# A change to a kernel

A Trainium2 kernel in Tile for eight cores. Each change is traced through the code before it is run; then its result is given, and at the end why.

## The inputs

From the reference program:

~~~python
kernel_name = 'mk_decoder_preln_d1_seqx_r8_2ab441'
~~~

The reference program's inputs, by name, type and shape, before any split over the cores:

~~~text
x: bfloat16 [4, 256, 128]
ctx_1024: bfloat16 [4, 256, 128]
L0_attn_W_qkv: bfloat16 [3072, 128]
L0_attn_b_qkv: bfloat16 [3072]
L0_attn_W_o: bfloat16 [128, 1024]
L0_attn_b_o: bfloat16 [128]
L0_xattn_Wq: bfloat16 [128, 128]
L0_xattn_bq: bfloat16 [128]
L0_xattn_Wk: bfloat16 [128, 128]
L0_xattn_bk: bfloat16 [128]
L0_xattn_Wv: bfloat16 [128, 128]
L0_xattn_bv: bfloat16 [128]
L0_xattn_Wo: bfloat16 [128, 128]
L0_xattn_bo: bfloat16 [128]
L0_ffn_Wr: bfloat16 [128, 8]
L0_ffn_br: bfloat16 [8]
L0_ffn_W1: bfloat16 [8, 128, 512]
L0_ffn_b1: bfloat16 [8, 512]
L0_ffn_W2: bfloat16 [8, 512, 128]
L0_ffn_b2: bfloat16 [8, 128]
~~~

## The kernel

This version passes the check below.

~~~python
import concourse.tile as tile, concourse.bass as bass
from concourse import mybir
from concourse.replica_groups import get_cc_xor_peer_info
BF = mybir.dt.bfloat16
F32 = mybir.dt.float32
A = mybir.ActivationFunctionType
AX = mybir.AxisListType
ALU = mybir.AluOpType
EPS_RMS = 1.1920929e-07
EPS_LN = 1e-05
ET = mybir.EngineType
def input_shard_spec():
    return {
        "x": (("core_a", "core_b"), None, None),
        "ctx_1024": (("core_a", "core_b"), None, None),
        "L0_attn_W_qkv": ("hbm", None),
        "L0_attn_b_qkv": ("hbm",),
        "L0_attn_W_o": (None, "hbm"),
    }
def kernel(tc, ins, outs):
    nc = tc.nc
    out = outs[0]
    G = [list(range(8))]
    PE, DVE, ACT, POOL, SP = nc.tensor, nc.vector, nc.scalar, nc.gpsimd, nc.sync
    with tc.sbuf_pool(name="sb", bufs=1) as sb, tc.psum_pool(name="pp", bufs=7) as pp, tc.psum_pool(name="pw", bufs=1) as pw, \
            tc.manual_schedule(engines={ET.PE, ET.DVE, ET.Activation, ET.Pool, ET.SP}):
        def S(name, shape, dt=BF):
            return sb.tile(shape, dt, name=name)
        def bank():
            return pp.tile([128, 512], F32, name="bank")
        def bankb():
            return pp.tile([128, 1024], BF, name="bankb", tag="bank")
        def row(ap):
            return ap.rearrange("(o n) -> o n", o=1)
        def col(ap):
            return ap.rearrange("(p o) -> p o", o=1)
        xt = S("xt", [128, 2, 128])
        wqkv = S("wqkv", [128, 4, 3, 128])
        bq4 = S("bq4", [4, 128, 3])
        bqr = S("bqr", [1, 1536])
        ctx = S("ctx", [128, 2, 128])
        wo = S("wo", [128, 4, 128])
        xw = {n: S("x" + n, [128, 128]) for n in ("Wk", "Wv", "Wq", "Wo")}
        xbc = {n: S("x" + n, [128, 1]) for n in ("bq", "bk", "bv")}
        xbo = S("xbo", [1, 128])
        xo = S("xo", [128, 128])
        bo = S("bo", [128, 128])
        wr = S("wr", [128, 8])
        br = S("br", [1, 8])
        b1c = S("b1c", [128, 128])
        b2r = S("b2r", [1, 8, 128])
        w1 = S("w1", [128, 8, 512])
        w2 = S("w2", [128, 8, 4, 128])
        SP.dma_start(out=xt[:], in_=ins["x"][0].rearrange("(b p) d -> p b d", p=128))
        SP.dma_start(out=wqkv[:], in_=ins["L0_attn_W_qkv"].rearrange("(g p c) d -> p g c d", p=128, c=3))
        ACT.dma_start(out=bq4[:], in_=ins["L0_attn_b_qkv"].rearrange("(g p c) -> g p c", p=128, c=3))
        ACT.preload_act_table_set("natural_log_exp_and_others")
        SP.dma_start(out=ctx[:], in_=ins["ctx_1024"][0].rearrange("(b p) d -> p b d", p=128))
        SP.dma_start(out=xw["Wk"][:], in_=ins["L0_xattn_Wk"][:, :])
        SP.dma_start(out=bqr[:], in_=row(ins["L0_attn_b_qkv"]))
        SP.dma_start(out=xbc["bk"][:], in_=col(ins["L0_xattn_bk"]))
        SP.dma_start(out=wo[:], in_=ins["L0_attn_W_o"].rearrange("o (g p) -> o g p", p=128))
        SP.dma_start(out=xw["Wv"][:], in_=ins["L0_xattn_Wv"][:, :])
        SP.dma_start(out=b1c[:, 0:32].rearrange("p (e c) -> p e c", c=4), in_=ins["L0_ffn_b1"].rearrange("e (p c) -> p e c", c=4))
        pid = SP.partition_id()
        SP.dma_start(out=xo[:], in_=ins["x"][0, bass.ds(pid % 2 * 128, 128), :])
        SP.dma_start(out=bo[:], in_=ins["L0_attn_b_o"][:].partition_broadcast(128))
        SP.dma_start(out=xbc["bv"][:], in_=col(ins["L0_xattn_bv"]))
        SP.dma_start(out=xbo[:], in_=row(ins["L0_xattn_bo"]))
        SP.dma_start(out=xw["Wo"][:], in_=ins["L0_xattn_Wo"][:, :])
        SP.dma_start(out=xw["Wq"][:], in_=ins["L0_xattn_Wq"][:, :])
        SP.dma_start(out=xbc["bq"][:], in_=col(ins["L0_xattn_bq"]))
        SP.dma_start(out=b2r[:], in_=ins["L0_ffn_b2"].rearrange("(o e) h -> o e h", o=1))
        SP.dma_start(out=wr[:], in_=ins["L0_ffn_Wr"][:, :])
        SP.dma_start(out=br[:], in_=row(ins["L0_ffn_br"]))
        zb = S("zb", [128, 512])
        DVE.memset(zb[:], 0.0)
        scratch = pw.tile([128, 512], F32, name="scratch")
        def warm(n, cols=512):
            for _ in range(n):
                PE.matmul(scratch[:, 0:cols], lhsT=zb[:, 0:128], rhs=zb[:, 0:cols], start=True, stop=True)
        mk0 = S("mk0", [128, 2, 256])
        DVE.memset(mk0[:], 0.0)
        epsr = S("epsr", [128, 2], F32)
        POOL.memset(epsr[:, 0:1], EPS_RMS * EPS_LN)
        POOL.memset(epsr[:, 1:2], EPS_LN)
        idf = S("idf", [128, 128], F32)
        POOL.memset(idf[:], 0.0)
        POOL.affine_select(out=idf[:], in_=idf[:], compare_op=ALU.not_equal, fill=1.0, base=0, pattern=[[-1, 128]], channel_multiplier=1)
        idb = S("idb", [128, 128])
        POOL.affine_select(out=mk0[:, :, 0:128], in_=mk0[:, :, 0:128], compare_op=ALU.is_ge, fill=-1.0e30, base=0, pattern=[[0, 2], [1, 128]], channel_multiplier=-1)
        ones = S("ones", [1, 128])
        DVE.memset(ones[:], 1.0)
        onesf = S("onesf", [1, 128], F32)
        DVE.memset(onesf[:], 1.0)
        V9 = S("V9", [128, 2, 16, 9])
        DVE.memset(V9[:, :, :, 8:9], 1.0)
        DVE.tensor_copy(idb[:], idf[:])
        pidv = DVE.partition_id()
        POOL.dma_start(out=w1[:], in_=ins["L0_ffn_W1"].rearrange("e d h -> d e h"))
        POOL.dma_start(out=w2[:], in_=ins["L0_ffn_W2"].rearrange("e (p c) d -> p e c d", c=4))
        hm = S("hm", [128, 16], F32)
        POOL.memset(b1c[:, 32:128], 0.0)
        POOL.memset(hm[:], 1.0)
        POOL.affine_select(out=hm[:], in_=hm[:], compare_op=ALU.is_ge, fill=0.0, base=0, pattern=[[-8, 16]], channel_multiplier=1)
        POOL.affine_select(out=hm[:], in_=hm[:], compare_op=ALU.is_ge, fill=0.0, base=7, pattern=[[8, 16]], channel_multiplier=-1)
        hm4 = S("hm4", [128, 4], F32)
        bkf = S("bkf", [128, 1], F32)
        bqxf = S("bqxf", [128, 1], F32)
        POOL.tensor_copy(bkf[:], xbc["bk"][:])
        xb = S("xb", [128, 128], F32)
        POOL.tensor_add(xb[:], xo[:], bo[:])
        Wof = S("Wof", [128, 128], F32)
        wrf = S("wrf", [128, 8], F32)
        brf = S("brf", [1, 8], F32)
        POOL.tensor_copy(Wof[:], xw["Wo"][:])
        POOL.tensor_copy(bqxf[:], xbc["bq"][:])
        POOL.tensor_copy(wrf[:], wr[:])
        POOL.tensor_copy(brf[:], br[:])
        def rstd(mv, name, rms):
            r = S(name, list(mv.shape[:-1]) + [1], F32)
            ACT.activation(r[:], mv[..., 1:2], A.Ln, bias=epsr[:, 0:1] if rms else epsr[:, 1:2], scale=(1.0 + EPS_RMS) if rms else 1.0)
            ACT.activation(r[:], r[:], A.Exp, scale=-0.5)
            return r
        warm(2)
        st = S("st", [128, 2, 6], F32)
        mv = S("mv", [128, 2, 2], F32)
        for b in range(2):
            DVE.bn_stats(st[:, b, :], xt[:, b, :])
        for b in range(2):
            DVE.bn_aggr(mv[:, b, :], st[:, b, :])
        rs = rstd(mv, "rs", True)
        nt = S("nt", [128, 2, 128])
        for b in range(2):
            DVE.tensor_scalar(nt[:, b, :], xt[:, b, :], mv[:, b, 0:1], rs[:, b, :], op0=ALU.subtract, op1=ALU.mult)
        UH = [(0, 2), (1, 3), (4, 6), (5, 7), (0, 2, 4, 6), (1, 3, 5, 7)]
        UN = [256, 256, 256, 256, 128, 128]
        St = [None] * 6
        def smask(u):
            St[u] = bank()
            rhs = mk0[:].rearrange("p a b -> p (a b)") if u < 4 else mk0[:, 0:1, 0:128].to_broadcast([128, 4, 128])
            PE.matmul(St[u][:], lhsT=idb[:], rhs=rhs, start=True, stop=False)
        WT = [S(f"WT{c}", [128, 4, 128]) for c in range(3)]
        def wtrans(c):
            p = bankb()
            for g in range(4):
                PE.transpose(p[:, g * 128 : (g + 1) * 128], wqkv[:, g, c, :], idb[:])
            return p
        def flat(t):
            return t[:].rearrange("p a b -> p (a b)")
        qkp = {}
        qkT = {(c, i): S(f"qkT{c}{i}", [128, 2, 256]) for c in range(2) for i in range(2)}
        def qkfill(c, i):
            qkp[c, i] = bank()
            PE.matmul(qkp[c, i][:], lhsT=bq4[:, :, c], rhs=idb[0:4, 2 * i : 2 * i + 2].unsqueeze(2).to_broadcast([4, 2, 256]), start=True, stop=False)
        def proj(c, i):
            for a in range(2):
                PE.matmul(qkp[c, i][:, a * 256 : (a + 1) * 256], lhsT=WT[c][:, 2 * i + a, :], rhs=nT[:], start=False, stop=(a == 1))
        def qkevac(eng, c, i):
            if eng is ACT:
                ACT.copy(flat(qkT[c, i]), qkp[c, i][:])
            else:
                DVE.tensor_copy(flat(qkT[c, i]), qkp[c, i][:])
        def smm(ua, ub):
            for i in range(len(UH[ua])):
                for u in (ua, ub):
                    h, n = UH[u][i], UN[u]
                    g, r = h // 2, slice(64 * (h % 2), 64 * (h % 2) + 64)
                    kb = 0 if u < 4 else 1
                    PE.matmul(St[u][:, i * n : (i + 1) * n], lhsT=qkT[1, g // 2][r, g % 2, kb * 128 : (kb + 1) * 128], rhs=qkT[0, g // 2][r, g % 2, kb * 128 : 256],
                              start=False, stop=(i == len(UH[u]) - 1))
        Eu = [S(f"E{u}", [128, len(UH[u]), UN[u]]) for u in range(6)]
        den = [S(f"den{u}", [128, len(UH[u])], F32) for u in range(6)]
        vs = [S(f"vs{u}", [128, len(UH[u]), 64]) for u in range(6)]
        junk = S("junk", [128, 256])
        def sexp(u, acc):
            n = UN[u]
            if acc:
                for i in range(len(UH[u])):
                    ACT.activation(Eu[u][:, i, :], St[u][:, i * n : (i + 1) * n], A.Exp, accum_out=den[u][:, i : i + 1])
            else:
                ACT.activation(flat(Eu[u]), St[u][:], A.Exp)
        def ssum(u):
            for i in range(len(UH[u])):
                DVE.tensor_scalar(junk[:, 0 : UN[u]], Eu[u][:, i, :], 1.0, None, op0=ALU.mult, op1=ALU.add, accum_out=den[u][:, i : i + 1])
        pv = [None, None]
        def vscale(u):
            n = len(UH[u])
            h0 = UH[u][0]
            src = pv[0 if u < 4 else 1][:].rearrange("p (h d) -> p h d", d=64)[:, h0 : h0 + 2 * n - 1 : 2, :]
            rec = S(f"rec{u}", [128, n], F32)
            DVE.reciprocal(rec[:], den[u][:])
            DVE.tensor_tensor(vs[u][:], src, rec[:].unsqueeze(2).to_broadcast([128, n, 64]), op=ALU.mult)
        smask(0)
        smask(1)
        warm(2)
        qkfill(0, 0)
        pw0 = wtrans(0)
        ACT.copy(flat(WT[0]), pw0[:, 0:512])
        pw1 = wtrans(1)
        DVE.tensor_copy(flat(WT[1]), pw1[:, 0:512])
        pT = bankb()
        for b in range(2):
            PE.transpose(pT[:, b * 128 : (b + 1) * 128], nt[:, b, :], idb[:])
        qkfill(1, 0)
        nT = S("nT", [128, 256])
        ACT.copy(nT[:], pT[:, 0:256])
        pc = bankb()
        for b in range(2):
            PE.transpose(pc[:, b * 128 : (b + 1) * 128], ctx[:, b, :], idb[:])
        cT = S("cT", [128, 256])
        DVE.tensor_copy(cT[:], pc[:, 0:256])
        proj(0, 0)
        proj(1, 0)
        qkevac(ACT, 0, 0)
        qkevac(DVE, 1, 0)
        qkfill(0, 1)
        proj(0, 1)
        qkfill(1, 1)
        proj(1, 1)
        warm(1)
        smm(0, 1)
        sexp(0, True)
        sexp(1, True)
        qkevac(DVE, 0, 1)
        qkevac(DVE, 1, 1)
        pw2 = wtrans(2)
        DVE.tensor_copy(flat(WT[2]), pw2[:, 0:512])
        smask(2)
        smask(3)
        smm(2, 3)
        sexp(2, False)
        sexp(3, True)
        for kb in range(2):
            pv[kb] = bank()
            PE.matmul(pv[kb][:], lhsT=ones[:], rhs=bqr[:].rearrange("o (n c) -> o c n", c=3)[:, 2, :], start=True, stop=False)
            PE.matmul(pv[kb][:], lhsT=nT[:, kb * 128 : (kb + 1) * 128], rhs=flat(WT[2]), start=False, stop=True)
        smask(4)
        smask(5)
        smm(4, 5)
        sexp(4, True)
        sexp(5, True)
        vscale(0)
        vscale(1)
        pk = bank()
        PE.matmul(pk[:, 0:256], lhsT=xw["Wk"][:], rhs=cT[:], start=True, stop=True)
        kc = S("kc", [128, 256])
        DVE.tensor_scalar(kc[:], pk[:, 0:256], bkf[:], None, op0=ALU.add)
        ssum(2)
        vscale(2)
        vscale(3)
        pwo = bankb()
        for g in range(4):
            PE.transpose(pwo[:, g * 128 : (g + 1) * 128], wo[:, g, :], idb[:])
        WoT = S("WoT", [128, 4, 128])
        DVE.tensor_copy(flat(WoT), pwo[:, 0:512])
        DVE.reduce_sum(hm4[:], hm[:].rearrange("p (a j) -> p j a", j=4), axis=AX.X)
        KX = S("KX", [128, 4, 256])
        for j in range(4):
            DVE.tensor_scalar(KX[:, j, :], kc[:], hm4[:, j : j + 1], None, op0=ALU.mult)
        pz = [bank(), bank()]
        for u in range(2):
            PE.matmul(pz[u][:], lhsT=zb[0:1, 0:128], rhs=zb[0:1, :], start=True, stop=False)
        def zmm(h, kb):
            g = h // 2
            u = [i for i in range(6) if h in UH[i] and (i < 4) == (kb == 0)][0]
            i = UH[u].index(h)
            o = pz[g // 2][64 * (h % 2) : 64 * (h % 2) + 64, (g % 2) * 256 : (g % 2) * 256 + 256]
            if kb == 0:
                PE.matmul(o, lhsT=vs[u][:, i, :], rhs=Eu[u][:, i, :], start=False, stop=False)
            else:
                PE.matmul(o[:, 128:256], lhsT=vs[u][:, i, :], rhs=Eu[u][:, i, :], start=False, stop=(g % 2 == 1))
        for h in range(8):
            zmm(h, 0)
        pvv = bank()
        for b in range(2):
            PE.matmul(pvv[:, b * 128 : (b + 1) * 128], lhsT=cT[:, b * 128 : (b + 1) * 128], rhs=xw["Wv"][:], start=True, stop=True)
        pb1 = bankb()
        PE.transpose(pb1[:, 0:128], b1c[:], idb[:])
        b1T = S("b1T", [128, 128])
        warm(3)
        vscale(4)
        vscale(5)
        for h in range(8):
            zmm(h, 1)
        zT = [S(f"zT{g}", [128, 256]) for g in range(4)]
        for g in range(4):
            (DVE.tensor_copy if g % 2 == 0 else ACT.copy)(zT[g][:], pz[g // 2][:, (g % 2) * 256 : (g % 2) * 256 + 256])
        warm(2)
        po = [bank(), bank()]
        for g in range(4):
            for qb in range(2):
                PE.matmul(po[qb][:, 0:128], lhsT=zT[g][:, qb * 128 : (qb + 1) * 128], rhs=WoT[:, g, :], start=(g == 0), stop=(g == 3))
        part = S("part", [128, 2, 128], F32)
        DVE.tensor_copy(part[:, 0, :], po[0][:, 0:128])
        ACT.copy(part[:, 1, :], po[1][:, 0:128])
        recv = S("recv", [128, 128], F32)
        with tc.collective(replica_groups=G, shared_outs=[recv[:]], sems=1, stream="pair") as cc:
            (sem,) = cc.sems
            for arm in tc.SwitchCoreId([ET.Pool], n=128):
                pi = get_cc_xor_peer_info(arm.logical, 1, node_id_4=arm.node_id_4)
                cc.remote_dma(recv[:], part[:, 1 - arm.logical % 2, :], remote_sem=sem, pid=pi.peer_pid, routing_id=pi.peer_routing_id, dma_engine_mask=pi.peer_dma_mask)
                cnt = bin(pi.peer_dma_mask).count("1")
            cc.wait_inc(sem, cnt, acquire=[recv[:]])
        ACT.copy(b1T[:], pb1[:, 0:128])
        ACT.copy(V9[:, :, :, 0:8], pvv[:, 0:256].rearrange("p (b h d) -> p b h d", b=2, d=8))
        pcv = bank()
        PE.matmul(pcv[:, 0:128], lhsT=xbc["bv"][:].to_broadcast([128, 128]), rhs=xw["Wo"][:], start=True, stop=False)
        PE.matmul(pcv[:, 0:128], lhsT=ones[:], rhs=xbo[:], start=False, stop=True)
        warm(6)
        x2a = S("x2a", [128, 128], F32)
        DVE.tensor_add(x2a[:], part[:, bass.ds(pidv % 2, 1), :].rearrange("p a b -> p (a b)"), xb[:])
        x2 = S("x2", [128, 128], F32)
        DVE.tensor_add(x2[:], x2a[:], recv[:])
        def layernorm(xin, name, dt, fill=None):
            s6 = S(name + "s", [128, 6], F32)
            DVE.bn_stats(s6[:], xin[:])
            m2 = S(name + "m", [128, 2], F32)
            DVE.bn_aggr(m2[:], s6[:])
            r = rstd(m2, name + "r", False)
            if fill:
                fill()
            y = S(name, [128, 128], dt)
            DVE.tensor_scalar(y[:], xin[:], m2[:, 0:1], r[:], op0=ALU.subtract, op1=ALU.mult)
            return y
        x2c = S("x2c", [128, 128], F32)
        n2 = layernorm(x2, "n2", BF, lambda: DVE.tensor_add(x2c[:], pcv[:, 0:128], x2[:]))
        pt2 = bankb()
        PE.transpose(pt2[:, 0:128], n2[:], idb[:])
        n2T = S("n2T", [128, 128])
        DVE.tensor_copy(n2T[:], pt2[:, 0:128])
        warm(1)
        pq2 = bank()
        PE.matmul(pq2[:, 0:128], lhsT=xw["Wq"][:], rhs=n2T[:], start=True, stop=True)
        QT = S("QT", [128, 128])
        DVE.tensor_scalar(QT[:], pq2[:, 0:128], bqxf[:], None, op0=ALU.add)
        warm(1)
        E2 = {}
        pO = [None, None]
        On = S("On", [128, 2, 64], F32)
        r16 = S("r16", [128, 2, 8, 1], F32)
        OT = [S(f"OT{i}", [128, 128], F32) for i in range(2)]
        def s2(hf, kb):
            ps = [bank(), bank()]
            for j in range(4):
                for qd in range(2):
                    quad = hf * 2 + qd
                    r = slice(32 * quad, 32 * quad + 32)
                    PE.matmul(ps[qd][:, j * 128 : (j + 1) * 128], lhsT=KX[r, j, kb * 128 : (kb + 1) * 128], rhs=QT[r, :], start=True, stop=True, tile_position=(32 * quad, 0))
            for qd in range(2):
                e = E2[hf * 2 + qd, kb] = S(f"E2_{hf}{qd}{kb}", [128, 4, 128])
                ACT.activation(flat(e), ps[qd][:], A.Exp, scale=float(8.0**-0.5))
        def pv2(hf):
            pO[hf] = bank()
            for hh in range(8):
                for kb in range(2):
                    h = hf * 8 + hh
                    PE.matmul(pO[hf][:, hh * 9 : hh * 9 + 9], lhsT=E2[h // 4, kb][:, h % 4, :], rhs=V9[:, kb, h, :], start=(kb == 0), stop=(kb == 1))
            pOv = pO[hf][:, 0:72].rearrange("p (h d) -> p h d", d=9)
            DVE.reciprocal(r16[:, hf, :, :], pOv[:, :, 8:9])
            DVE.tensor_tensor(On[:, hf, :].rearrange("p (h d) -> p h d", d=8), pOv[:, :, 0:8], r16[:, hf, :, :].to_broadcast([128, 8, 8]), op=ALU.mult)
        def ot2(hf):
            pot = bank()
            r = slice(64 * hf, 64 * hf + 64)
            PE.transpose(pot[r, 0:128], On[:, hf, :], idf[:])
            DVE.tensor_copy(OT[hf][r, :], pot[r, 0:128])
        ph = [None] * 8
        def b1fill(e):
            ph[e] = bank()
            PE.matmul(ph[e][:], lhsT=b1T[:], rhs=idb[:, 4 * e : 4 * e + 4].unsqueeze(2).to_broadcast([128, 4, 128]), start=True, stop=False)
        s2(0, 0)
        s2(0, 1)
        warm(2)
        s2(1, 0)
        warm(1)
        pv2(0)
        s2(1, 1)
        ot2(0)
        px = bank()
        PE.matmul(px[:, 0:128], lhsT=OT[0][0:64, :], rhs=Wof[0:64, :], start=True, stop=False)
        warm(3)
        pv2(1)
        b1fill(0)
        b1fill(1)
        ot2(1)
        b1fill(2)
        PE.matmul(px[:, 0:128], lhsT=OT[1][64:128, :], rhs=Wof[64:128, :], start=False, stop=True)
        x3 = S("x3", [128, 128], F32)
        DVE.tensor_add(x3[:], px[:, 0:128], x2c[:])
        b1fill(3)
        warm(6)
        n3 = layernorm(x3, "n3", F32)
        pt3 = bank()
        PE.transpose(pt3[:, 0:128], n3[:], idf[:])
        n3T = S("n3T", [128, 128])
        ACT.copy(n3T[:], pt3[:, 0:128])
        n3Tf = S("n3Tf", [128, 128], F32)
        DVE.tensor_copy(n3Tf[:], pt3[:, 0:128])
        H = [S(f"H{e}", [128, 512]) for e in range(8)]
        def up(e):
            fill = ph[e] is not None
            if not fill:
                ph[e] = bank()
            for c in range(4):
                PE.matmul(ph[e][:, c * 128 : (c + 1) * 128], lhsT=w1[:, e, c::4], rhs=n3T[:], start=not fill, stop=(not fill or c == 3))
        def relu_act(e):
            ACT.activation(H[e][:], ph[e][:], A.Relu)
        def relu_dve(e):
            DVE.tensor_scalar(H[e][:], ph[e][:], 0.0, None, op0=ALU.max)
        accs = [x3]
        wn = S("wn", [128, 8], F32)
        yo = {}
        def down(e):
            yo[e] = bank()
            PE.matmul(yo[e][:, 0:128], lhsT=ones[:], rhs=b2r[:, e, :], start=True, stop=False)
            for c in range(4):
                PE.matmul(yo[e][:, 0:128], lhsT=H[e][:, c * 128 : (c + 1) * 128], rhs=w2[:, e, c, :], start=False, stop=(c == 3))
        def acc(e):
            nacc = S(f"acc{e}", [128, 128], F32 if len(accs) < 8 else BF)
            DVE.scalar_tensor_tensor(nacc[:], yo[e][:, 0:128], wn[:, e : e + 1], accs[-1][:], op0=ALU.mult, op1=ALU.add)
            accs.append(nacc)
        up(0)
        relu_act(0)
        psc = bank()
        PE.matmul(psc[:, 0:8], lhsT=onesf[:], rhs=brf[:], start=True, stop=False)
        PE.matmul(psc[:, 0:8], lhsT=n3Tf[:], rhs=wrf[:], start=False, stop=True)
        up(1)
        sc = S("sc", [128, 8], F32)
        DVE.tensor_copy(sc[:], psc[:, 0:8])
        top = S("top", [128, 8], F32)
        DVE.max(top[:], sc[:])
        ml = S("ml", [128, 1], F32)
        DVE.tensor_scalar(ml[:], top[:, 0:1], -1.0, None, op0=ALU.mult)
        relu_dve(1)
        ex = S("ex", [128, 8], F32)
        ACT.activation(ex[:], sc[:], A.Exp, bias=ml[:])
        up(2)
        relu_act(2)
        wgt = S("wgt", [128, 8], F32)
        ssm = S("ssm", [128, 1], F32)
        DVE.scalar_tensor_tensor(wgt[:], sc[:], top[:, 1:2], ex[:], op0=ALU.is_ge, op1=ALU.mult, accum_out=ssm[:])
        rsm = S("rsm", [128, 1], F32)
        DVE.reciprocal(rsm[:], ssm[:])
        DVE.tensor_scalar(wn[:], wgt[:], rsm[:], None, op0=ALU.mult)
        up(3)
        relu_act(3)
        down(0)
        acc(0)
        b1fill(4)
        up(4)
        relu_dve(4)
        down(1)
        b1fill(5)
        up(5)
        relu_act(5)
        acc(1)
        down(2)
        b1fill(6)
        up(6)
        relu_act(6)
        acc(2)
        down(3)
        b1fill(7)
        up(7)
        relu_act(7)
        acc(3)
        for e in range(4, 8):
            down(e)
            acc(e)
        every = S("every", [128, 8, 128])
        with tc.collective(replica_groups=G, shared_outs=[every[:]], sems=1) as cc:
            (sem,) = cc.sems
            inc = cc.remote_dma_broadcast_einops(every[:], accs[-1][:], remote_sem=sem, repeat="R p f -> S p R f")
            cc.wait_inc(sem, inc, acquire=[every[:]])
        SP.dma_start(out=out.rearrange("a (b p) d -> p (a b) d", p=128), in_=every[:])
~~~

## The check

Each version is built for the chip and then run in the instruction-level simulator with its race detector on. The run must end, and the outputs must be finite and agree with the reference within bounds. A version can fail by a data race, a semaphore race, a deadlock, NaN or inf, wrong values, a read of memory that it has not written, or a refusal by the build. The simulator fills memory that was never written with NaN and refuses most reads of bytes that still belong to an earlier tile. Tile gives a tile its slot at its first write; tiles of one tag take their slots in the order in which the code first writes them, while other ready work may be reordered; a deadlock over slots is found when the kernel is built.

## Change 1, to the kernel above

~~~diff
--- before.py
+++ after.py
@@ -9,6 +9,8 @@
 EPS_RMS = 1.1920929e-07
 EPS_LN = 1e-05
 ET = mybir.EngineType
+I32 = mybir.dt.int32
+DEN_LO, DEN_HI = 1.0e-25, 1.0e25
 def input_shard_spec():
     return {
         "x": (("core_a", "core_b"), None, None),
@@ -36,8 +38,7 @@
             return ap.rearrange("(p o) -> p o", o=1)
         xt = S("xt", [128, 2, 128])
         wqkv = S("wqkv", [128, 4, 3, 128])
-        bq4 = S("bq4", [4, 128, 3])
-        bqr = S("bqr", [1, 1536])
+        bq4 = S("bq4", [128, 128, 3])
         ctx = S("ctx", [128, 2, 128])
         wo = S("wo", [128, 4, 128])
         xw = {n: S("x" + n, [128, 128]) for n in ("Wk", "Wv", "Wq", "Wo")}
@@ -48,33 +49,35 @@
         wr = S("wr", [128, 8])
         br = S("br", [1, 8])
         b1c = S("b1c", [128, 128])
-        b2r = S("b2r", [1, 8, 128])
+        b2 = S("b2", [128, 128])
         w1 = S("w1", [128, 8, 512])
         w2 = S("w2", [128, 8, 4, 128])
+        zb = S("zb", [128, 512])
+        DVE.memset(zb[:], 0.0)
+        DVE.memset(bq4[:], 0.0)
+        POOL.memset(b2[:], 0.0)
+        POOL.memset(b1c[:, 32:128], 0.0)
         SP.dma_start(out=xt[:], in_=ins["x"][0].rearrange("(b p) d -> p b d", p=128))
         SP.dma_start(out=wqkv[:], in_=ins["L0_attn_W_qkv"].rearrange("(g p c) d -> p g c d", p=128, c=3))
-        ACT.dma_start(out=bq4[:], in_=ins["L0_attn_b_qkv"].rearrange("(g p c) -> g p c", p=128, c=3))
+        ACT.dma_start(out=bq4[0:4], in_=ins["L0_attn_b_qkv"].rearrange("(g p c) -> g p c", p=128, c=3))
         ACT.preload_act_table_set("natural_log_exp_and_others")
+        ACT.dma_start(out=xbc["bk"][:], in_=col(ins["L0_xattn_bk"]))
         SP.dma_start(out=ctx[:], in_=ins["ctx_1024"][0].rearrange("(b p) d -> p b d", p=128))
         SP.dma_start(out=xw["Wk"][:], in_=ins["L0_xattn_Wk"][:, :])
-        SP.dma_start(out=bqr[:], in_=row(ins["L0_attn_b_qkv"]))
-        SP.dma_start(out=xbc["bk"][:], in_=col(ins["L0_xattn_bk"]))
         SP.dma_start(out=wo[:], in_=ins["L0_attn_W_o"].rearrange("o (g p) -> o g p", p=128))
         SP.dma_start(out=xw["Wv"][:], in_=ins["L0_xattn_Wv"][:, :])
         SP.dma_start(out=b1c[:, 0:32].rearrange("p (e c) -> p e c", c=4), in_=ins["L0_ffn_b1"].rearrange("e (p c) -> p e c", c=4))
         pid = SP.partition_id()
-        SP.dma_start(out=xo[:], in_=ins["x"][0, bass.ds(pid % 2 * 128, 128), :])
+        SP.dma_start(out=xo[:], in_=ins["x"][0].rearrange("(p t) d -> p t d", t=2)[:, bass.ds(pid % 2, 1), :].rearrange("p t d -> p (t d)"))
         SP.dma_start(out=bo[:], in_=ins["L0_attn_b_o"][:].partition_broadcast(128))
         SP.dma_start(out=xbc["bv"][:], in_=col(ins["L0_xattn_bv"]))
         SP.dma_start(out=xbo[:], in_=row(ins["L0_xattn_bo"]))
         SP.dma_start(out=xw["Wo"][:], in_=ins["L0_xattn_Wo"][:, :])
         SP.dma_start(out=xw["Wq"][:], in_=ins["L0_xattn_Wq"][:, :])
         SP.dma_start(out=xbc["bq"][:], in_=col(ins["L0_xattn_bq"]))
-        SP.dma_start(out=b2r[:], in_=ins["L0_ffn_b2"].rearrange("(o e) h -> o e h", o=1))
+        SP.dma_start(out=b2[0:8, :], in_=ins["L0_ffn_b2"][:, :])
         SP.dma_start(out=wr[:], in_=ins["L0_ffn_Wr"][:, :])
         SP.dma_start(out=br[:], in_=row(ins["L0_ffn_br"]))
-        zb = S("zb", [128, 512])
-        DVE.memset(zb[:], 0.0)
         scratch = pw.tile([128, 512], F32, name="scratch")
         def warm(n, cols=512):
             for _ in range(n):
@@ -89,6 +92,8 @@
         POOL.affine_select(out=idf[:], in_=idf[:], compare_op=ALU.not_equal, fill=1.0, base=0, pattern=[[-1, 128]], channel_multiplier=1)
         idb = S("idb", [128, 128])
         POOL.affine_select(out=mk0[:, :, 0:128], in_=mk0[:, :, 0:128], compare_op=ALU.is_ge, fill=-1.0e30, base=0, pattern=[[0, 2], [1, 128]], channel_multiplier=-1)
+        onec = S("onec", [128, 1], F32)
+        DVE.memset(onec[:], 1.0)
         ones = S("ones", [1, 128])
         DVE.memset(ones[:], 1.0)
         onesf = S("onesf", [1, 128], F32)
@@ -97,10 +102,7 @@
         DVE.memset(V9[:, :, :, 8:9], 1.0)
         DVE.tensor_copy(idb[:], idf[:])
         pidv = DVE.partition_id()
-        POOL.dma_start(out=w1[:], in_=ins["L0_ffn_W1"].rearrange("e d h -> d e h"))
-        POOL.dma_start(out=w2[:], in_=ins["L0_ffn_W2"].rearrange("e (p c) d -> p e c d", c=4))
         hm = S("hm", [128, 16], F32)
-        POOL.memset(b1c[:, 32:128], 0.0)
         POOL.memset(hm[:], 1.0)
         POOL.affine_select(out=hm[:], in_=hm[:], compare_op=ALU.is_ge, fill=0.0, base=0, pattern=[[-8, 16]], channel_multiplier=1)
         POOL.affine_select(out=hm[:], in_=hm[:], compare_op=ALU.is_ge, fill=0.0, base=7, pattern=[[8, 16]], channel_multiplier=-1)
@@ -108,15 +110,29 @@
         bkf = S("bkf", [128, 1], F32)
         bqxf = S("bqxf", [128, 1], F32)
         POOL.tensor_copy(bkf[:], xbc["bk"][:])
+        POOL.dma_start(out=w1[:], in_=ins["L0_ffn_W1"].rearrange("e d h -> d e h"))
+        POOL.dma_start(out=w2[:], in_=ins["L0_ffn_W2"].rearrange("e (p c) d -> p e c d", c=4))
         xb = S("xb", [128, 128], F32)
         POOL.tensor_add(xb[:], xo[:], bo[:])
-        Wof = S("Wof", [128, 128], F32)
-        wrf = S("wrf", [128, 8], F32)
-        brf = S("brf", [1, 8], F32)
-        POOL.tensor_copy(Wof[:], xw["Wo"][:])
-        POOL.tensor_copy(bqxf[:], xbc["bq"][:])
-        POOL.tensor_copy(wrf[:], wr[:])
-        POOL.tensor_copy(brf[:], br[:])
+        def check_rows(d, name):
+            n = d.shape[-1]
+            c1 = S(name + "c", [128, n], F32)
+            c2 = S(name + "d", [128, n], F32)
+            cnt = S(name + "n", [128, 1], F32)
+            DVE.tensor_scalar(c1[:], d, DEN_LO, None, op0=ALU.is_ge)
+            DVE.scalar_tensor_tensor(c2[:], d, DEN_HI, c1[:], op0=ALU.is_le, op1=ALU.mult, accum_out=cnt[:])
+            return cnt
+        def check_sum(cnt):
+            p = bank()
+            PE.matmul(p[0:1, 0:1], lhsT=cnt[:], rhs=onec[:], start=True, stop=True)
+            return p
+        def check_flag(p, n, name):
+            fl = S(name, [1, 1], I32)
+            DVE.tensor_scalar(fl[:], p[0:1, 0:1], 128.0 * n - 0.5, None, op0=ALU.is_lt)
+            return fl
+        def load_flag(fl):
+            return nc.values_load(fl[0:1, 0:1], engines=(ET.Pool, ET.Activation, ET.PE, ET.DVE), min_val=0, max_val=1,
+                                  skip_runtime_bounds_check_because="the flag is the result of a comparison")
         def rstd(mv, name, rms):
             r = S(name, list(mv.shape[:-1]) + [1], F32)
             ACT.activation(r[:], mv[..., 1:2], A.Ln, bias=epsr[:, 0:1] if rms else epsr[:, 1:2], scale=(1.0 + EPS_RMS) if rms else 1.0)
@@ -152,7 +168,7 @@
         qkT = {(c, i): S(f"qkT{c}{i}", [128, 2, 256]) for c in range(2) for i in range(2)}
         def qkfill(c, i):
             qkp[c, i] = bank()
-            PE.matmul(qkp[c, i][:], lhsT=bq4[:, :, c], rhs=idb[0:4, 2 * i : 2 * i + 2].unsqueeze(2).to_broadcast([4, 2, 256]), start=True, stop=False)
+            PE.matmul(qkp[c, i][:], lhsT=bq4[:, :, c], rhs=idb[:, 2 * i : 2 * i + 2].unsqueeze(2).to_broadcast([128, 2, 256]), start=True, stop=False)
         def proj(c, i):
             for a in range(2):
                 PE.matmul(qkp[c, i][:, a * 256 : (a + 1) * 256], lhsT=WT[c][:, 2 * i + a, :], rhs=nT[:], start=False, stop=(a == 1))
@@ -161,137 +177,182 @@
                 ACT.copy(flat(qkT[c, i]), qkp[c, i][:])
             else:
                 DVE.tensor_copy(flat(qkT[c, i]), qkp[c, i][:])
-        def smm(ua, ub):
-            for i in range(len(UH[ua])):
-                for u in (ua, ub):
+        def smm(*us):
+            for i in range(len(UH[us[0]])):
+                for u in us:
                     h, n = UH[u][i], UN[u]
                     g, r = h // 2, slice(64 * (h % 2), 64 * (h % 2) + 64)
                     kb = 0 if u < 4 else 1
                     PE.matmul(St[u][:, i * n : (i + 1) * n], lhsT=qkT[1, g // 2][r, g % 2, kb * 128 : (kb + 1) * 128], rhs=qkT[0, g // 2][r, g % 2, kb * 128 : 256],
                               start=False, stop=(i == len(UH[u]) - 1))
         Eu = [S(f"E{u}", [128, len(UH[u]), UN[u]]) for u in range(6)]
-        den = [S(f"den{u}", [128, len(UH[u])], F32) for u in range(6)]
+        dens = S("dens", [128, 16], F32)
+        UO = [0, 2, 4, 6, 8, 12]
+        den = [dens[:, UO[u] : UO[u] + len(UH[u])] for u in range(6)]
         vs = [S(f"vs{u}", [128, len(UH[u]), 64]) for u in range(6)]
-        junk = S("junk", [128, 256])
         def sexp(u, acc):
             n = UN[u]
             if acc:
                 for i in range(len(UH[u])):
-                    ACT.activation(Eu[u][:, i, :], St[u][:, i * n : (i + 1) * n], A.Exp, accum_out=den[u][:, i : i + 1])
+                    ACT.activation(Eu[u][:, i, :], St[u][:, i * n : (i + 1) * n], A.Exp, accum_out=dens[:, UO[u] + i : UO[u] + i + 1])
             else:
                 ACT.activation(flat(Eu[u]), St[u][:], A.Exp)
-        def ssum(u):
-            for i in range(len(UH[u])):
-                DVE.tensor_scalar(junk[:, 0 : UN[u]], Eu[u][:, i, :], 1.0, None, op0=ALU.mult, op1=ALU.add, accum_out=den[u][:, i : i + 1])
         pv = [None, None]
+        rec = S("rec", [128, 16], F32)
+        def vrec(a, b):
+            DVE.reciprocal(rec[:, a:b], dens[:, a:b])
         def vscale(u):
             n = len(UH[u])
             h0 = UH[u][0]
             src = pv[0 if u < 4 else 1][:].rearrange("p (h d) -> p h d", d=64)[:, h0 : h0 + 2 * n - 1 : 2, :]
-            rec = S(f"rec{u}", [128, n], F32)
-            DVE.reciprocal(rec[:], den[u][:])
-            DVE.tensor_tensor(vs[u][:], src, rec[:].unsqueeze(2).to_broadcast([128, n, 64]), op=ALU.mult)
+            DVE.tensor_tensor(vs[u][:], src, rec[:, UO[u] : UO[u] + n].unsqueeze(2).to_broadcast([128, n, 64]), op=ALU.mult)
         smask(0)
         smask(1)
         warm(2)
-        qkfill(0, 0)
+        pw1 = wtrans(1)
+        DVE.tensor_copy(flat(WT[1]), pw1[:, 0:512])
         pw0 = wtrans(0)
         ACT.copy(flat(WT[0]), pw0[:, 0:512])
-        pw1 = wtrans(1)
-        DVE.tensor_copy(flat(WT[1]), pw1[:, 0:512])
         pT = bankb()
         for b in range(2):
             PE.transpose(pT[:, b * 128 : (b + 1) * 128], nt[:, b, :], idb[:])
         qkfill(1, 0)
+        qkfill(0, 0)
         nT = S("nT", [128, 256])
-        ACT.copy(nT[:], pT[:, 0:256])
+        DVE.tensor_copy(nT[:], pT[:, 0:256])
+        proj(1, 0)
+        proj(0, 0)
+        qkevac(ACT, 0, 0)
         pc = bankb()
         for b in range(2):
             PE.transpose(pc[:, b * 128 : (b + 1) * 128], ctx[:, b, :], idb[:])
         cT = S("cT", [128, 256])
         DVE.tensor_copy(cT[:], pc[:, 0:256])
-        proj(0, 0)
-        proj(1, 0)
-        qkevac(ACT, 0, 0)
         qkevac(DVE, 1, 0)
+        DVE.reduce_sum(hm4[:], hm[:].rearrange("p (a j) -> p j a", j=4), axis=AX.X)
         qkfill(0, 1)
         proj(0, 1)
         qkfill(1, 1)
         proj(1, 1)
-        warm(1)
         smm(0, 1)
         sexp(0, True)
         sexp(1, True)
+        pk = bank()
+        PE.matmul(pk[:, 0:256], lhsT=xw["Wk"][:], rhs=cT[:], start=True, stop=True)
         qkevac(DVE, 0, 1)
         qkevac(DVE, 1, 1)
         pw2 = wtrans(2)
         DVE.tensor_copy(flat(WT[2]), pw2[:, 0:512])
         smask(2)
         smask(3)
+        def pvmm(kb):
+            pv[kb] = bank()
+            for g in range(4):
+                PE.matmul(pv[kb][:, g * 128 : (g + 1) * 128], lhsT=idb[:, g : g + 1].to_broadcast([128, 128]), rhs=bq4[:, :, 2], start=(g == 0), stop=False)
+            PE.matmul(pv[kb][:], lhsT=nT[:, kb * 128 : (kb + 1) * 128], rhs=flat(WT[2]), start=False, stop=True)
         smm(2, 3)
         sexp(2, False)
         sexp(3, True)
-        for kb in range(2):
-            pv[kb] = bank()
-            PE.matmul(pv[kb][:], lhsT=ones[:], rhs=bqr[:].rearrange("o (n c) -> o c n", c=3)[:, 2, :], start=True, stop=False)
-            PE.matmul(pv[kb][:], lhsT=nT[:, kb * 128 : (kb + 1) * 128], rhs=flat(WT[2]), start=False, stop=True)
         smask(4)
         smask(5)
         smm(4, 5)
         sexp(4, True)
         sexp(5, True)
+        pvmm(0)
+        kc = S("kc", [128, 256])
+        DVE.tensor_scalar(kc[:], pk[:, 0:256], bkf[:], None, op0=ALU.add)
+        KX = S("KX", [128, 4, 256])
+        for j in range(4):
+            POOL.tensor_scalar(KX[:, j, :], kc[:], hm4[:, j : j + 1], None, op0=ALU.mult)
+        Wof = S("Wof", [128, 128], F32)
+        wrf = S("wrf", [128, 8], F32)
+        brf = S("brf", [1, 8], F32)
+        POOL.tensor_copy(Wof[:], xw["Wo"][:])
+        POOL.tensor_copy(bqxf[:], xbc["bq"][:])
+        POOL.tensor_copy(wrf[:], wr[:])
+        POOL.tensor_copy(brf[:], br[:])
+        b1f = S("b1f", [128, 32], F32)
+        POOL.tensor_copy(b1f[:], b1c[:, 0:32])
+        DVE.reduce_sum(dens[:, 4:6], Eu[2][:], axis=AX.X)
+        vrec(0, 8)
         vscale(0)
         vscale(1)
-        pk = bank()
-        PE.matmul(pk[:, 0:256], lhsT=xw["Wk"][:], rhs=cT[:], start=True, stop=True)
-        kc = S("kc", [128, 256])
-        DVE.tensor_scalar(kc[:], pk[:, 0:256], bkf[:], None, op0=ALU.add)
-        ssum(2)
         vscale(2)
         vscale(3)
+        pvmm(1)
         pwo = bankb()
         for g in range(4):
             PE.transpose(pwo[:, g * 128 : (g + 1) * 128], wo[:, g, :], idb[:])
         WoT = S("WoT", [128, 4, 128])
+        vrec(8, 12)
+        vscale(4)
         DVE.tensor_copy(flat(WoT), pwo[:, 0:512])
-        DVE.reduce_sum(hm4[:], hm[:].rearrange("p (a j) -> p j a", j=4), axis=AX.X)
-        KX = S("KX", [128, 4, 256])
-        for j in range(4):
-            DVE.tensor_scalar(KX[:, j, :], kc[:], hm4[:, j : j + 1], None, op0=ALU.mult)
-        pz = [bank(), bank()]
-        for u in range(2):
-            PE.matmul(pz[u][:], lhsT=zb[0:1, 0:128], rhs=zb[0:1, :], start=True, stop=False)
+        pz = [None] * 4
+        def zfill(g):
+            pz[g] = bank()
+            PE.matmul(pz[g][:, 0:256], lhsT=zb[:, 0:128], rhs=zb[:, 0:256], start=True, stop=False)
         def zmm(h, kb):
             g = h // 2
             u = [i for i in range(6) if h in UH[i] and (i < 4) == (kb == 0)][0]
             i = UH[u].index(h)
-            o = pz[g // 2][64 * (h % 2) : 64 * (h % 2) + 64, (g % 2) * 256 : (g % 2) * 256 + 256]
+            o = pz[g][64 * (h % 2) : 64 * (h % 2) + 64, 0:256]
             if kb == 0:
                 PE.matmul(o, lhsT=vs[u][:, i, :], rhs=Eu[u][:, i, :], start=False, stop=False)
             else:
-                PE.matmul(o[:, 128:256], lhsT=vs[u][:, i, :], rhs=Eu[u][:, i, :], start=False, stop=(g % 2 == 1))
-        for h in range(8):
+                PE.matmul(o[:, 128:256], lhsT=vs[u][:, i, :], rhs=Eu[u][:, i, :], start=False, stop=True)
+        for g in range(4):
+            zfill(g)
+        for h in range(4):
             zmm(h, 0)
-        pvv = bank()
-        for b in range(2):
-            PE.matmul(pvv[:, b * 128 : (b + 1) * 128], lhsT=cT[:, b * 128 : (b + 1) * 128], rhs=xw["Wv"][:], start=True, stop=True)
-        pb1 = bankb()
-        PE.transpose(pb1[:, 0:128], b1c[:], idb[:])
-        b1T = S("b1T", [128, 128])
-        warm(3)
-        vscale(4)
+        warm(1)
+        for h in range(4, 8):
+            zmm(h, 0)
+        warm(2)
+        for h in (0, 2, 4, 6):
+            zmm(h, 1)
+        vrec(12, 16)
         vscale(5)
-        for h in range(8):
+        cnt1 = check_rows(dens[:], "k1")
+        pf1 = check_sum(cnt1)
+        for h in (1, 3, 5, 7):
             zmm(h, 1)
         zT = [S(f"zT{g}", [128, 256]) for g in range(4)]
-        for g in range(4):
-            (DVE.tensor_copy if g % 2 == 0 else ACT.copy)(zT[g][:], pz[g // 2][:, (g % 2) * 256 : (g % 2) * 256 + 256])
-        warm(2)
-        po = [bank(), bank()]
-        for g in range(4):
+        part = S("part", [128, 2, 128], F32)
+        def zevac():
+            for g in range(4):
+                (DVE.tensor_copy if g % 2 == 0 else ACT.copy)(zT[g][:], pz[g][:, 0:256])
+        po = [None, None]
+        def oproj():
             for qb in range(2):
-                PE.matmul(po[qb][:, 0:128], lhsT=zT[g][:, qb * 128 : (qb + 1) * 128], rhs=WoT[:, g, :], start=(g == 0), stop=(g == 3))
-        part = S("part", [128, 2, 128], F32)
+                if po[qb] is None:
+                    po[qb] = bank()
+            for g in range(4):
+                for qb in range(2):
+                    PE.matmul(po[qb][:, 0:128], lhsT=zT[g][:, qb::2], rhs=WoT[:, g, :], start=(g == 0), stop=(g == 3))
+        fl1 = check_flag(pf1, 16, "fl1")
+        zevac()
+        rv1 = load_flag(fl1)
+        oproj()
+        with tc.If(rv1 > 0):
+            nm1 = S("nm1", [128, 16], F32)
+            for kb in range(2):
+                pvmm(kb)
+                for u in range(4) if kb == 0 else (4, 5):
+                    n, k = UN[u], len(UH[u])
+                    smask(u)
+                    smm(u)
+                    DVE.tensor_reduce(nm1[:, UO[u] : UO[u] + k], St[u][:].rearrange("p (h q) -> p h q", q=n), axis=AX.X, op=ALU.max, negate=True)
+                    for i in range(k):
+                        ACT.activation(Eu[u][:, i, :], St[u][:, i * n : (i + 1) * n], A.Exp, bias=nm1[:, UO[u] + i : UO[u] + i + 1], accum_out=dens[:, UO[u] + i : UO[u] + i + 1])
+                    vrec(UO[u], UO[u] + k)
+                    vscale(u)
+            for g in range(4):
+                zfill(g)
+            for kb in range(2):
+                for h in range(8):
+                    zmm(h, kb)
+            zevac()
+            oproj()
         DVE.tensor_copy(part[:, 0, :], po[0][:, 0:128])
         ACT.copy(part[:, 1, :], po[1][:, 0:128])
         recv = S("recv", [128, 128], F32)
@@ -302,6 +363,12 @@
                 cc.remote_dma(recv[:], part[:, 1 - arm.logical % 2, :], remote_sem=sem, pid=pi.peer_pid, routing_id=pi.peer_routing_id, dma_engine_mask=pi.peer_dma_mask)
                 cnt = bin(pi.peer_dma_mask).count("1")
             cc.wait_inc(sem, cnt, acquire=[recv[:]])
+        pvv = bank()
+        for b in range(2):
+            PE.matmul(pvv[:, b * 128 : (b + 1) * 128], lhsT=cT[:, b * 128 : (b + 1) * 128], rhs=xw["Wv"][:], start=True, stop=True)
+        pb1 = bankb()
+        PE.transpose(pb1[:, 0:128], b1c[:], idb[:])
+        b1T = S("b1T", [128, 128])
         ACT.copy(b1T[:], pb1[:, 0:128])
         ACT.copy(V9[:, :, :, 0:8], pvv[:, 0:256].rearrange("p (b h d) -> p b h d", b=2, d=8))
         pcv = bank()
@@ -312,7 +379,7 @@
         DVE.tensor_add(x2a[:], part[:, bass.ds(pidv % 2, 1), :].rearrange("p a b -> p (a b)"), xb[:])
         x2 = S("x2", [128, 128], F32)
         DVE.tensor_add(x2[:], x2a[:], recv[:])
-        def layernorm(xin, name, dt, fill=None):
+        def layernorm(xin, name, dt, fill=None, y=None):
             s6 = S(name + "s", [128, 6], F32)
             DVE.bn_stats(s6[:], xin[:])
             m2 = S(name + "m", [128, 2], F32)
@@ -320,7 +387,7 @@
             r = rstd(m2, name + "r", False)
             if fill:
                 fill()
-            y = S(name, [128, 128], dt)
+            y = y or S(name, [128, 128], dt)
             DVE.tensor_scalar(y[:], xin[:], m2[:, 0:1], r[:], op0=ALU.subtract, op1=ALU.mult)
             return y
         x2c = S("x2c", [128, 128], F32)
@@ -335,7 +402,7 @@
         QT = S("QT", [128, 128])
         DVE.tensor_scalar(QT[:], pq2[:, 0:128], bqxf[:], None, op0=ALU.add)
         warm(1)
-        E2 = {}
+        E2 = {(q, kb): S(f"E2_{q}{kb}", [128, 4, 128]) for q in range(4) for kb in range(2)}
         pO = [None, None]
         On = S("On", [128, 2, 64], F32)
         r16 = S("r16", [128, 2, 8, 1], F32)
@@ -348,10 +415,9 @@
                     r = slice(32 * quad, 32 * quad + 32)
                     PE.matmul(ps[qd][:, j * 128 : (j + 1) * 128], lhsT=KX[r, j, kb * 128 : (kb + 1) * 128], rhs=QT[r, :], start=True, stop=True, tile_position=(32 * quad, 0))
             for qd in range(2):
-                e = E2[hf * 2 + qd, kb] = S(f"E2_{hf}{qd}{kb}", [128, 4, 128])
-                ACT.activation(flat(e), ps[qd][:], A.Exp, scale=float(8.0**-0.5))
-        def pv2(hf):
-            pO[hf] = bank()
+                ACT.activation(flat(E2[hf * 2 + qd, kb]), ps[qd][:], A.Exp, scale=float(8.0**-0.5))
+        def pv2(hf, t=None):
+            pO[hf] = t or bank()
             for hh in range(8):
                 for kb in range(2):
                     h = hf * 8 + hh
@@ -359,8 +425,8 @@
             pOv = pO[hf][:, 0:72].rearrange("p (h d) -> p h d", d=9)
             DVE.reciprocal(r16[:, hf, :, :], pOv[:, :, 8:9])
             DVE.tensor_tensor(On[:, hf, :].rearrange("p (h d) -> p h d", d=8), pOv[:, :, 0:8], r16[:, hf, :, :].to_broadcast([128, 8, 8]), op=ALU.mult)
-        def ot2(hf):
-            pot = bank()
+        def ot2(hf, t=None):
+            pot = t or bank()
             r = slice(64 * hf, 64 * hf + 64)
             PE.transpose(pot[r, 0:128], On[:, hf, :], idf[:])
             DVE.tensor_copy(OT[hf][r, :], pot[r, 0:128])
@@ -372,24 +438,53 @@
         s2(0, 1)
         warm(2)
         s2(1, 0)
-        warm(1)
+        warm(2)
         pv2(0)
         s2(1, 1)
+        warm(2)
         ot2(0)
-        px = bank()
-        PE.matmul(px[:, 0:128], lhsT=OT[0][0:64, :], rhs=Wof[0:64, :], start=True, stop=False)
-        warm(3)
+        b1fill(0)
         pv2(1)
-        b1fill(0)
+        px = [bank()]
+        PE.matmul(px[0][:, 0:128], lhsT=OT[0][0:64, :], rhs=Wof[0:64, :], start=True, stop=False)
         b1fill(1)
+        cnt2 = check_rows(r16[:].rearrange("p a h o -> p (a h o)"), "k2")
         ot2(1)
         b1fill(2)
-        PE.matmul(px[:, 0:128], lhsT=OT[1][64:128, :], rhs=Wof[64:128, :], start=False, stop=True)
+        PE.matmul(px[0][:, 0:128], lhsT=OT[1][64:128, :], rhs=Wof[64:128, :], start=False, stop=True)
+        pf2 = check_sum(cnt2)
         x3 = S("x3", [128, 128], F32)
-        DVE.tensor_add(x3[:], px[:, 0:128], x2c[:])
-        b1fill(3)
-        warm(6)
-        n3 = layernorm(x3, "n3", F32)
+        n3 = S("n3", [128, 128], F32)
+        def ln3(k, fill=None):
+            DVE.tensor_add(x3[:], px[0][:, 0:128], x2c[:])
+            layernorm(x3, "n3" + k, F32, fill, n3)
+        def xo2():
+            b1fill(3)
+            warm(5)
+        fl2 = check_flag(pf2, 16, "fl2")
+        rv2 = []
+        ln3("a", lambda: rv2.append(load_flag(fl2)))
+        xo2()
+        with tc.If(rv2[0] > 0):
+            scale = float(8.0**-0.5)
+            nm2 = S("nm2", [128, 16], F32)
+            Eq = S("Eq", [128, 256])
+            ps, pe, px[0] = bank(), bankb(), bank()
+            for h in range(16):
+                r = slice(32 * (h // 4), 32 * (h // 4) + 32)
+                PE.matmul(ps[:, 0:256], lhsT=QT[r, :], rhs=KX[r, h % 4, :], start=True, stop=True, tile_position=(32 * (h // 4), 0))
+                DVE.tensor_reduce(nm2[:, h : h + 1], ps[:, 0:256], axis=AX.X, op=ALU.max, negate=True)
+                DVE.tensor_scalar(nm2[:, h : h + 1], nm2[:, h : h + 1], scale, None, op0=ALU.mult)
+                ACT.activation(Eq[:], ps[:, 0:256], A.Exp, bias=nm2[:, h : h + 1], scale=scale)
+                for kb in range(2):
+                    PE.transpose(pe[:, kb * 128 : (kb + 1) * 128], Eq[:, kb * 128 : (kb + 1) * 128], idb[:])
+                for kb in range(2):
+                    DVE.tensor_copy(E2[h // 4, kb][:, h % 4, :], pe[:, kb * 128 : (kb + 1) * 128])
+            for hf in range(2):
+                pv2(hf, ps)
+                ot2(hf, ps)
+                PE.matmul(px[0][:, 0:128], lhsT=OT[hf][64 * hf : 64 * hf + 64, :], rhs=Wof[64 * hf : 64 * hf + 64, :], start=(hf == 0), stop=(hf == 1))
+            ln3("b")
         pt3 = bank()
         PE.transpose(pt3[:, 0:128], n3[:], idf[:])
         n3T = S("n3T", [128, 128])
@@ -407,16 +502,22 @@
             ACT.activation(H[e][:], ph[e][:], A.Relu)
         def relu_dve(e):
             DVE.tensor_scalar(H[e][:], ph[e][:], 0.0, None, op0=ALU.max)
+        def relu_dve4(e):
+            for c in range(4):
+                DVE.tensor_scalar(H[e][:, c * 128 : (c + 1) * 128], ph[e][:, c * 128 : (c + 1) * 128], b1f[:, 4 * e + c : 4 * e + c + 1], 0.0, op0=ALU.add, op1=ALU.max)
+        def relu_act4(e):
+            for c in range(4):
+                ACT.activation(H[e][:, c * 128 : (c + 1) * 128], ph[e][:, c * 128 : (c + 1) * 128], A.Relu, bias=b1f[:, 4 * e + c : 4 * e + c + 1])
         accs = [x3]
         wn = S("wn", [128, 8], F32)
+        fin = S("fin", [128, 128])
         yo = {}
         def down(e):
             yo[e] = bank()
-            PE.matmul(yo[e][:, 0:128], lhsT=ones[:], rhs=b2r[:, e, :], start=True, stop=False)
             for c in range(4):
-                PE.matmul(yo[e][:, 0:128], lhsT=H[e][:, c * 128 : (c + 1) * 128], rhs=w2[:, e, c, :], start=False, stop=(c == 3))
+                PE.matmul(yo[e][:, 0:128], lhsT=H[e][:, c * 128 : (c + 1) * 128], rhs=w2[:, e, c, :], start=(c == 0), stop=(c == 3))
         def acc(e):
-            nacc = S(f"acc{e}", [128, 128], F32 if len(accs) < 8 else BF)
+            nacc = S(f"acc{e}", [128, 128], F32) if e < 7 else fin
             DVE.scalar_tensor_tensor(nacc[:], yo[e][:, 0:128], wn[:, e : e + 1], accs[-1][:], op0=ALU.mult, op1=ALU.add)
             accs.append(nacc)
         up(0)
@@ -446,23 +547,29 @@
         relu_act(3)
         down(0)
         acc(0)
-        b1fill(4)
         up(4)
-        relu_dve(4)
+        relu_dve4(4)
         down(1)
-        b1fill(5)
+        pwt = bank()
+        PE.transpose(pwt[0:8, 0:128], wn[:], idf[:])
+        wnT = S("wnT", [8, 128])
+        ACT.copy(wnT[:], pwt[0:8, 0:128])
         up(5)
-        relu_act(5)
+        relu_act4(5)
         acc(1)
         down(2)
-        b1fill(6)
         up(6)
-        relu_act(6)
+        relu_act4(6)
+        pb2 = bank()
+        PE.matmul(pb2[:, 0:128], lhsT=wnT[:], rhs=b2[0:8, :], start=True, stop=True)
         acc(2)
         down(3)
         b1fill(7)
         up(7)
         relu_act(7)
+        accb = S("accb", [128, 128], F32)
+        DVE.tensor_add(accb[:], pb2[:, 0:128], accs[-1][:])
+        accs.append(accb)
         acc(3)
         for e in range(4, 8):
             down(e)
@@ -470,6 +577,6 @@
         every = S("every", [128, 8, 128])
         with tc.collective(replica_groups=G, shared_outs=[every[:]], sems=1) as cc:
             (sem,) = cc.sems
-            inc = cc.remote_dma_broadcast_einops(every[:], accs[-1][:], remote_sem=sem, repeat="R p f -> S p R f")
+            inc = cc.remote_dma_broadcast_einops(every[:], fin[:], remote_sem=sem, repeat="R p f -> S p R f")
             cc.wait_inc(sem, inc, acquire=[every[:]])
-        SP.dma_start(out=out.rearrange("a (b p) d -> p (a b) d", p=128), in_=every[:])
+        SP.dma_start(out=out.rearrange("a (p t) d -> p a (t d)", t=2), in_=every[:].rearrange("p (a t) d -> p a (t d)", t=2))
~~~

### Trace

1. Hunks in order.
 - `I32`, `DEN_LO`, `DEN_HI` constants.
 - `bq4` becomes [128,128,3]; `bqr` goes; `b2r` becomes `b2` [128,128]. `zb`, `bq4`, `b2`, `b1c` memsets come first.
 - DMAs: `bq4[0:4]`, `bk` on ACT, `xo` takes rows 2p+t, `b2[0:8]`.
 - `onec`; `w1`/`w2` loads move after `bkf`; four casts move later; `check_rows`, `check_sum`, `check_flag`, `load_flag` are new.
 - `qkfill` contracts over K=128. `smm(*us)`. `dens`/`rec` are [128,16]. `junk` and `ssum` go.
 - Attention is reordered; `pvmm`, four `pz` banks, `zfill`, `KX` on POOL, `b1f`.
 - `oproj` reads `zT[g][:, qb::2]`; first `tc.If` with `nm1`.
 - `pvv`/`pb1` move after the pair exchange. `layernorm` gets `y`.
 - `E2` is preallocated, `pv2`/`ot2` take a tile, second `tc.If` with `nm2`, `Eq`, `ps`, `pe`, `px`.
 - FFN: `relu_dve4`, `relu_act4`, `wnT`, `pb2`, `accb`, `fin`; output DMA.

2. Early writes. `DVE.memset(bq4[:], 0.0)` covers all 128 partitions, then the DMA fills `bq4[0:4]`: an overlapping write on one tile, hence a tracked dependency. `qkfill` gives out[m, a·256+q] = sum_k bq4[k,m,c]·idb[k,2i+a] = bq4[2i+a,m,c]. The zero rows keep NaN out. `b2` is read only at `b2[0:8, :]`. `b1c` has 0:32 by DMA and 32:128 by memset, so `b1f` and the transpose read written bytes.

3. Row permutation. `xo` on core parity t holds row 2p+t. `zT[g][:, qb::2]` has 128 columns, q=2p+qb, so `part[:, qb, :]` holds the same rows. The parity `pidv % 2` picks the local half, and `1 - arm.logical % 2` sends the peer's. At the output, R=(a t) and out row 2p+t: `"a (p t) d -> p a (t d)"` against `"p (a t) d -> p a (t d)"`. Core 5: a=2, t=1, rows 1,3,...,255. Shapes agree at [128,4,256]. The t dimension of size 1 with step 128 merges with d. The intermediate stages act per row, so no mix of old and new order remains.

4. Denominators. `UO = [0,2,4,6,8,12]` with widths 2,2,2,2,4,4 fills 16 columns. `sexp` writes all but 4:6; `DVE.reduce_sum(dens[:, 4:6], Eu[2][:])` writes those in F32 before `vrec(0, 8)`. `vrec(8,12)` precedes `vscale(4)`, `vrec(12,16)` precedes `vscale(5)`. `check_rows(dens[:])` follows them all. Nothing is read unwritten.

5. `pvmm`: does a group with only g==0 carrying start lose columns? g=0 clears the bits over the whole bank and sets columns 0:128. g=1,2,3 find clear bits and overwrite 128:512. The last matmul over 512 columns adds. This is the one-`first_mm` idiom that the Trainium skill's PSUM page gives (disjoint columns). Value: idb column g selects bq4[g,n,2], equal to the old bias n=(g p).

6. `pz`: `zfill(g)` writes all 128 partitions × 256 columns with start, so every later `start=False` matmul of 64 partitions adds. Head 5: g=2, partitions 64:128, vs1/E... UH[3]=(5,7) gives u=3, i=0 for kb 0 and u=5, i=2 for kb 1. vs5 is written by `vscale(5)` before the odd heads are issued. Correct.

7. Slots, 7 of tag "bank", first half. St0, St1, pw1, pw0, pT, qkp10, qkp00 = 7. pc needs pw1's slot, freed by a DVE copy that waits only on earlier PE work. qkp01, qkp11, pk, pw2 with St0, St1 stay at 6; St2 makes 7, and St3 waits on evacuations that need nothing later. pk is held until `kc`, which needs `bkf` from POOL, itself behind the early `bk` DMA. Later: pv1, pwo, pz0..3, pf1 = 7. po0 and po1 reuse pv1 and pwo, both released by DVE work queued earlier. No cycle.

8. First flag. cnt is 16 per row, sum 2048, tested `< 2047.5`; output 0 or 1 into I32, PSUM read by DVE, legal. Matmul is F32 × F32, K=128, output 1×1. All four engines used in the block get the value through `load_flag`; SP has no instruction in the block. Its handling by the builder is not printed.

9. First `If` body. po0, po1 live; pv, St one or two at a time; then pz0..3, six in all with po. It reads `nT`, `WT[2]`, `qkT`, `bq4`, `mk0`, all bufs=1 uniquely named tiles still intact. The maximum is taken per key along queries, the same axis as `dens`, so the shift cancels in E/den. `zevac` and `oproj` restart with start at g==0. If skipped, po holds the outer result. Both arms agree in value.

10. POOL order: `KX` needs `kc` and `hm4` from DVE, `Wof` and others need SP loads; no DVE instruction before `kc` waits on those. The operands lie in SBUF, so the no-PSUM rule for GpSimd holds. `bqxf` is written before `QT` reads it; `wrf`, `brf`, `Wof` likewise.

11. Slots, second half. ph0, ph1, ph2, px, pO1, pot stay at 6 or fewer. pf2 comes after pot's copy was needed by the px matmul. At `b1fill(3)`: ph0..3, px, pf2 = 6. Inside the `If`: ph0..3 plus ps, pe, new px = 7. The old px is last read by the `tensor_add` of `ln3("a")` and pf2 by `check_flag`, both outside and before the block. Exactly full, no eighth tile: `pv2(hf, ps)` and `ot2(hf, ps)` reuse ps. This closes.

12. Second body. For h=0, 7, 15 rows are 0:32, 32:64, 96:128, KX index 0, 3, 3. Could matmuls of different row tiles meet in ps? h=4 writes ps only after DVE and ACT have read h=3's result, a dependency that orders them. Eq is [query, 256 context]; transposes give [context, query], matching `E2[h // 4, kb][:, h % 4, :]`. `ln3("b")` rewrites `x3` and `n3` with temporary names "n3bs", "n3bm", "n3br", distinct from "n3a...". `t or bank()` rests on a tile being true in Python; no printed line contradicts that.

13. Second flag: `r16` has 128×16 entries, all written by both `pv2` calls before `check_rows`. Same threshold holds.

14. FFN. For e=4,5,6 `ph[e]` is None, so each column block gets its own start and stop. Bias `b1f[:, 4*e+c]` is hidden unit 4p+c, matching `c::4`. e=0..3 and 7 keep `b1fill`. `pb2` = sum_e wn·b2[e]: `pwt[0:8,0:128]` is an F32 transpose, `wnT` [8,128] BF, `b2[0:8]`, both starting at partition 0. `accb` adds to acc2, acc(3) continues from accb, and e=7 writes `fin`, which is broadcast. b2 is counted once. Slots yo1, pwt, ph5, yo2, ph6, pb2, yo3, ph7 are each freed by DVE or ACT work that needs only earlier matmuls.

15. Space: `bqr` (3072 B), `b2r` (2048 B), `junk` (512 B) leave; small tiles enter. There is no net growth.

16. Weighing. No step found a fault. The riskiest new access is the second `If` with all seven banks in use, closed by `ps` being passed to `pv2` and `ot2`, and by the old px being read before the block. What remains uncertain is the builder's treatment of `tc.If` with values loaded on four engines. The forecast is that the version passes.

Verdict before the run: it passes the check (chance of passing: 80 in 100).

### Result

The version passed the check.

## Why change 1 passed

A near version deadlocked:

~~~text
concourse.bass_interp.DeadlockException: Deadlock detected!
Tile bank_873 (needed by I-870, BassTileConditionalBlock from kernel.py::468) is waiting for a slot of tag 'bank' (without tag= or offset=, a tile's tag is its name) of pool 'pp' (bufs=7); only 4 of that tag's slots are held (by bank_806, bank_829, bank_839, bank_863), but this control-flow block can't start until as many are free as its body uses.
If the tiles on a line above must be live at the same time, raise bufs= for their tag or give some of them another tag.
Core 0, ins I-1090, InstMatmult from kernel.py::492 deadlocked waiting for instruction I-1088, InstTensorScalarPtr from kernel.py::391 to complete in instruction I-1090
[cut]
~~~

From that version to this one (the hunks that bear on the fault; one other is left out):

~~~diff
--- before.py
+++ after.py
@@ -417,6 +417,6 @@
             for qd in range(2):
                 ACT.activation(flat(E2[hf * 2 + qd, kb]), ps[qd][:], A.Exp, scale=float(8.0**-0.5))
-        def pv2(hf):
-            pO[hf] = bank()
+        def pv2(hf, t=None):
+            pO[hf] = t or bank()
             for hh in range(8):
                 for kb in range(2):
@@ -426,6 +426,6 @@
             DVE.reciprocal(r16[:, hf, :, :], pOv[:, :, 8:9])
             DVE.tensor_tensor(On[:, hf, :].rearrange("p (h d) -> p h d", d=8), pOv[:, :, 0:8], r16[:, hf, :, :].to_broadcast([128, 8, 8]), op=ALU.mult)
-        def ot2(hf):
-            pot = bank()
+        def ot2(hf, t=None):
+            pot = t or bank()
             r = slice(64 * hf, 64 * hf + 64)
             PE.transpose(pot[r, 0:128], On[:, hf, :], idf[:])
@@ -470,12 +470,11 @@
             nm2 = S("nm2", [128, 16], F32)
             Eq = S("Eq", [128, 256])
+            ps, pe, px[0] = bank(), bankb(), bank()
             for h in range(16):
                 r = slice(32 * (h // 4), 32 * (h // 4) + 32)
-                ps = bank()
                 PE.matmul(ps[:, 0:256], lhsT=QT[r, :], rhs=KX[r, h % 4, :], start=True, stop=True, tile_position=(32 * (h // 4), 0))
                 DVE.tensor_reduce(nm2[:, h : h + 1], ps[:, 0:256], axis=AX.X, op=ALU.max, negate=True)
                 DVE.tensor_scalar(nm2[:, h : h + 1], nm2[:, h : h + 1], scale, None, op0=ALU.mult)
                 ACT.activation(Eq[:], ps[:, 0:256], A.Exp, bias=nm2[:, h : h + 1], scale=scale)
-                pe = bankb()
                 for kb in range(2):
                     PE.transpose(pe[:, kb * 128 : (kb + 1) * 128], Eq[:, kb * 128 : (kb + 1) * 128], idb[:])
@@ -483,8 +482,6 @@
                     DVE.tensor_copy(E2[h // 4, kb][:, h % 4, :], pe[:, kb * 128 : (kb + 1) * 128])
             for hf in range(2):
-                pv2(hf)
-                ot2(hf)
-                if hf == 0:
-                    px[0] = bank()
+                pv2(hf, ps)
+                ot2(hf, ps)
                 PE.matmul(px[0][:, 0:128], lhsT=OT[hf][64 * hf : 64 * hf + 64, :], rhs=Wof[64 * hf : 64 * hf + 64, :], start=(hf == 0), stop=(hf == 1))
             ln3("b")
~~~

The place that the near version's message concerns is the second conditional block. `b1fill(0)` to `b1fill(3)` keep `ph[0]` to `ph[3]` live across it, since `up` accumulates into them afterwards. That takes 4 of the 7 slots of tag `bank`. The body takes its tiles once, in `ps, pe, px[0] = bank(), bankb(), bank()`, and `pv2(hf, ps)` and `ot2(hf, ps)` reuse `ps`, so it needs 3, and 4 + 3 = 7. The old `px` and `pf2` are last read by the `ln3("a")` add and `check_flag`, both before the block.

The rule comes from the message: a control-flow block "can't start until as many are free as its body uses". In the near version only four slots were held, so 3 were free, yet I-870, the conditional block, never started. Its body called `bank()` or `bankb()` 37 times: 16 for `ps`, 16 for `pe`, 2 in `pv2`, 2 in `ot2`, 1 for `px`. How many of these the builder counts is not printed, but it must exceed 3. The first block makes 12 with `po` live and passes. The wait of I-1090 on I-1088 is likely downstream of the blocked body.

The run does not show that either fallback body executed with correct values; no printed line says whether either was entered.

On a chip. No chip run of this version is shown, and a pass in the simulator leaves that open.

The trace in hindsight. The forecast was right. Step 11 decided it: `ph0..3 plus ps, pe, new px = 7`, with old `px` and `pf2` released before the block. It did not state that a block must have its slots free before starting, though its count satisfies that rule. Step 8 is wrong in one detail: it speaks of four engines used in the block, but the bodies issue work only on PE, DVE and ACT. Pool gets the flag and has no instruction in either body, which does not change the verdict. The other steps hold when recomputed. The result settles step 16's doubt about the build and schedule of `tc.If`, and step 12's reliance on `t or bank()`. Step 8 left the flag's builder handling to unprinted code. The value claims in steps 9 and 12 for the fallback bodies stay unconfirmed.

To carry over. When a conditional block is added to a kernel with a shared PSUM tag and tiles that its body does not use stay live across it, add those tiles to all the tiles its body uses, not only those needed at once, and keep the sum within `bufs`; allocating once and reusing tiles in the body's loop keeps that number small.
